# A change to a kernel

A Trainium2 kernel in raw Bass. Each change is traced through the code before it is run; then its result is given, and at the end why.

## The inputs

From the reference program:

~~~python
kernel_name = 'mk_seq_preln_d2_jaxref_r4_9aa738'
~~~

The reference program's inputs, by name, type and shape:

~~~text
L0_attn_x: float32 [4, 512, 512]
L0_attn_W_qkv: float32 [1536, 512]
L0_attn_W_o: float32 [512, 512]
L0_ffn_w1: float32 [1365, 512]
L0_ffn_w3: float32 [1365, 512]
L0_ffn_w2: float32 [512, 1365]
L1_attn_W_xproj: float32 [160, 512]
L1_attn_W_dt: float32 [512, 128]
L1_attn_b_dt: float32 [512]
L1_attn_A_log: float32 [512, 16]
L1_attn_D_param: float32 [512]
L1_ffn_ln1_w: float32 [512]
L1_ffn_ln2_w: float32 [512]
L1_ffn_kv_d_w: float32 [512, 128]
L1_ffn_q_d_w: float32 [512, 128]
L1_ffn_k_u_w: float32 [128, 256]
L1_ffn_v_u_w: float32 [128, 512]
L1_ffn_q_u_w: float32 [128, 256]
L1_ffn_rope_k_w: float32 [512, 256]
L1_ffn_rope_q_w: float32 [128, 256]
L1_ffn_o_w: float32 [512, 512]
L1_ffn_sh_gate: float32 [512, 256]
L1_ffn_sh_up: float32 [512, 256]
L1_ffn_sh_down: float32 [256, 512]
L1_ffn_r_gate: float32 [7, 512, 256]
L1_ffn_r_up: float32 [7, 512, 256]
L1_ffn_r_down: float32 [7, 256, 512]
L1_ffn_router_w: float32 [512, 7]
L1_ffn_router_b: float32 [7]
~~~

## The kernel

This version passes the check below. Parts that the changes do not touch are left out, as marked.

~~~python
from contextlib import ExitStack
import numpy as np
import concourse.bass as bass
from concourse import mybir
F32 = mybir.dt.float32
F32R = mybir.dt.float32r
BF16 = mybir.dt.bfloat16
U32 = mybir.dt.uint32
I32 = mybir.dt.int32
ALU = mybir.AluOpType
ACT = mybir.ActivationFunctionType
AX = mybir.AxisListType
P = 128
B, T, C = 4, 512, 512
NT = T // P
NK = C // P
NH, HD = 16, 32
RD = HD // 2
# ... lines 19 to 22 left out
NS = 16
# ... lines 24 to 32 left out
SCALE = HD ** -0.5
LN_EPS, RMS_EPS, HEAD_EPS = 1e-5, 1e-5, 1.1920929e-07
# ... lines 35 to 38 left out
for _name, _n in (("wo", NK * C), ("wx", NK * RANK), ("wbc", NK * 96), ("wdt", C), ("wkvd", NK * P),
                  ("wqd", NK * P), ("wq", C), ("wk", C // 2), ("wv", C), ("wkr", NK * C // 2),
                  ("wo1", NK * C), ("wr", NK * 8), ("ident", P), ("bdt", NK), ("dpar", NK),
                  ("alog", NK * NS), ("ln1", NK), ("ln2", NK), ("cos", NT * HD), ("sin", NT * HD),
                  ("cosd", NT * 2 * RD), ("sind", NT * 2 * RD), ("rb", 8), ("iota", 8),
                  ("ln2row", C), ("edges", OVER), ("first", 8), ("shift", 8), ("over", OVER)):
    PACK[_name] = (_at, _at + _n)
    _at += _n
NPACK = _at
NLATE = PACK["ident"][0]
NPACKB = NS * P + 4 * P
NU = NH * NT
NP = NH // 2
def stack_of(h, j):
    r = NT + 2 * h + j
    return divmod(r, NT) if r < NG * NT else None
def d_transposes():
    for i in range(NT):
        yield ("stack", 1, 0, i), ("dve", "act")[i % 2]
    for u in range(NU + 2):
        h, i = divmod(u, NT)
        if u < NU and i % 2 == 0 and stack_of(h, i // 2):
            g, t = stack_of(h, i // 2)
            yield ("stack", 1, g, t), ("dve", "act")[t % 2]
        if u >= 2:
            yield ("p", u - 2), ("dve", "act")[(u - 2) % NT >= 2]
T_USES = ([(("norm", 0, i), "act") for i in range(NT)]
          + [(("qk", i, z), ("act", "dve")[z]) for i in range(NT) for z in range(2)]
# ... lines 67 to 73 stand in the diff
T_INDEX = {key: n for n, (key, _) in enumerate(T_USES)}
T_ENGINE = dict(T_USES)
T_COUNT = {key: sum(e == eng for _, e in T_USES[:n + 1]) for n, (key, eng) in enumerate(T_USES)}
T_BANK, T_BEFORE, _held = {}, {}, {}
for _n, (_key, _) in enumerate(T_USES):
    _banks = (0, 1, 5) if _key[0] == "p" or _key[:2] == ("stack", 1) else (0, 1)
    T_BANK[_key] = _banks[_n % len(_banks)]
    T_BEFORE[_key] = _held.get(T_BANK[_key])
    _held[T_BANK[_key]] = _key
def build(nc, x_in, pack_in, packb_in, wqkv_in, tern_in, exp_in, tern_q, xg, yg, out):
    KB = 1024
    base = 16512
    offs = {}
    def region(name, size):
        nonlocal base
        offs[name] = base
        base += size
    def at(name, shape, dtype, reg, off=0):
        return nc.alloc_sbuf_tensor_at(name, shape, dtype, offset=offs[reg] + off)
    region("pack", -(-NPACK * 4 // 32) * 32)
    region("packb", -(-NPACKB * 2 // 32) * 32)
    region("ring", 3 * ESIZE * 4)
# ... lines 96 to 110 left out
    VA = at("VA", [P, NT, NP, 3, HD], F32, "tern")
# ... lines 112 to 119 left out
    MV = small("MV", [P, NT, 2])
    RS = small("RS", [P, NT, 4])
    HALF = small("HALF", [P, 32])
# ... lines 123 to 127 left out
    AN = small("AN", [P, NK * NS])
    AB = small("AB", [P, NK * NS])
# ... lines 130 to 133 left out
    PR = small("PR", [P, NT, 8])
# ... lines 135 to 140 left out
    OH = small("OH", [P, 2, NT, 8])
# ... lines 142 to 156 left out
    XNT = at("XNT", [P, NK, T], F32, "arena", 16 * KB)
# ... lines 158 to 163 left out
    RA = at("RA", [P, T], F32, "arena", 64 * KB)
# ... lines 165 to 167 left out
    AOT = at("AOT", [P, NK, T], F32, "arena", 16 * KB)
# ... lines 169 to 186 left out
    Y = at("Y", [P, NK, T], F32, "arena", 40 * KB)
    DR = at("DR", [P, T], F32, "arena", 48 * KB)
    HC = at("HC", [P, 2, 2, T], F32, "tern")
# ... lines 190 to 215 left out
    def cst(name):
        a, b = PACK[name]
        return pack[:, a:b]
    wo = cst("wo").rearrange("p (k n) -> p k n", k=NK)
    wo1 = cst("wo1").rearrange("p (k n) -> p k n", k=NK)
    wx = cst("wx").rearrange("p (k n) -> p k n", k=NK)
    wbc = cst("wbc").rearrange("p (k n) -> p k n", k=NK)
    wdt = cst("wdt")
    wkvd = cst("wkvd").rearrange("p (k n) -> p k n", k=NK)
    wqd = cst("wqd").rearrange("p (k n) -> p k n", k=NK)
    wq, wk, wv = cst("wq"), cst("wk"), cst("wv")
    wkr = cst("wkr").rearrange("p (k n) -> p k n", k=NK)
    wr = cst("wr").rearrange("p (k n) -> p k n", k=NK)
    ident = cst("ident")
    cos_a = cst("cos").rearrange("p (i d) -> p i d", i=NT)
    sin_a = cst("sin").rearrange("p (i d) -> p i d", i=NT)
    cos_d = cst("cosd").rearrange("p (i s d) -> p i s d", i=NT, s=2)
    sin_d = cst("sind").rearrange("p (i s d) -> p i s d", i=NT, s=2)
    sel = packb[0:96, 0:NS * P].rearrange("p (r n) -> p r n", n=P)
    identb, mask_q, lower, onesb = (packb[:, NS * P + n * P:NS * P + (n + 1) * P] for n in range(4))
# ... lines 236 to 240 left out
    with ExitStack() as ctx:
        ps = ctx.enter_context(nc.psum_tensor("ps", [P, 8, 512], F32))
        sems = []
        def sem(name):
            s = ctx.enter_context(nc.semaphore(name))
            sems.append(s.num)
            return s
        x_loaded = sem("x_loaded")
        const_loaded = sem("const_loaded")
        wqkv_loaded = sem("wqkv_loaded")
        tern_loaded = [sem(f"tern_loaded{j}") for j in range(3)]
        gu_loaded = [sem(f"gu_loaded{j}") for j in range(NR)]
        dn_loaded = [sem(f"dn_loaded{j}") for j in range(NR)]
        xb_loaded = [sem(f"xb_loaded{j}") for j in range(2)]
        y_stored = [sem(f"y_stored{j}") for j in range(2)]
        moved = [sem(f"rows_moved{n}") for n in range(2 * NT)]
        zeros_sent = sem("zeros_sent")
        next_loaded = sem("next_loaded")
        stored = sem("stored")
        quant_stored = [sem(f"quant_stored{j}") for j in range(3)]
        late_loaded = sem("late_loaded")
        masks_loaded = sem("masks_loaded")
        raw_loaded = [sem(f"raw_loaded{j}") for j in range(2)]
        abs_parts = sem("abs_parts")
        abs_sums = sem("abs_sums")
        thr_ready = sem("thr_ready")
        quant_lt = sem("quant_lt")
        quant_ready = sem("quant_ready")
        an_exp = sem("an_exp")
        an_neg = sem("an_neg")
        x_added = sem("x_added")
# ... lines 272 to 277 stand in the diff
        pool_step = sem("pool_step")
        t_full = sem("t_full")
        t_free = {"act": sem("t_free_act"), "dve": sem("t_free_dve")}
        lat_done = sem("lat_done")
        lat_copied = sem("lat_copied")
        qk_done = sem("qk_done")
        v_done = sem("v_done")
        v_copied = sem("v_copied")
        qk_squared = sem("qk_squared")
        rope_parts = sem("rope_parts")
        rope_done = sem("rope_done")
        ss_ready = sem("ss_ready")
        rn_ready = sem("rn_ready")
        rn_recip = sem("rn_recip")
        p_copied = sem("p_copied")
        qn_ready = sem("qn_ready")
        stack_hi = sem("stack_hi")
        stack_ready = sem("stack_ready")
        a_scores = sem("a_scores")
        a_exp = sem("a_exp")
        a_pv = sem("a_pv")
        a_sel = sem("a_sel")
# ... lines 300 to 318 left out
        c_dr = sem("c_dr")
        c_drs = sem("c_drs")
        c_bc = sem("c_bc")
        c_split = sem("c_split")
        c_z = sem("c_z")
        c_abs = sem("c_abs")
        c_exp = sem("c_exp")
        c_ln = sem("c_ln")
        c_rb = sem("c_rb")
        c_bt = sem("c_bt")
        c_bt_out = sem("c_bt_out")
        c_delta = sem("c_delta")
        c_u = sem("c_u")
        c_ut = sem("c_ut")
        c_ut_out = sem("c_ut_out")
        c_ut_first = sem("c_ut_first")
        c_zero = sem("c_zero")
        c_ub = sem("c_ub")
        c_b = sem("c_b")
        c_rowC = sem("c_rowC")
        c_da = sem("c_da")
        ones_set = sem("ones_set")
# ... lines 341 to 346 stand in the diff
        e_sig = sem("e_sig")
        e_step = sem("e_step")
        e_gate = sem("e_gate")
        e_up = sem("e_up")
        e_tanh = sem("e_tanh")
        e_g1 = sem("e_g1")
        e_ge = sem("e_ge")
        e_down = sem("e_down")
        e_acc = sem("e_acc")
        e_comb = sem("e_comb")
        r_mask = sem("r_mask")
        r_count = sem("r_count")
        r_step = sem("r_step")
        r_idx = sem("r_idx")
        r_over = sem("r_over")
        m_x = sem("m_x")
        m_xt = sem("m_xt")
        m_g = sem("m_g")
        m_tanh = sem("m_tanh")
        m_eg = sem("m_eg")
        m_h = sem("m_h")
        m_t = sem("m_t")
# ... lines 369 to 378 left out
        def tile(i):
            return slice(i * P, (i + 1) * P)
        def t_bank(pe, key):
            if T_BEFORE[key]:
                t_emptied(pe, T_BEFORE[key])
            return T_BANK[key]
        def t_emptied(eng, key):
            eng.wait_ge(t_free[T_ENGINE[key]], T_COUNT[key])
        def pe_norm(pe, k, i):
            pe.wait_ge(n_xn, 4 * k + i + 1)
            bank = t_bank(pe, ("norm", k, i))
            for j in range(NK):
                last = pe.transpose(ps[:, bank, tile(j)], (XS[:, i] if k == 4 else XN[:, i % 2])[:, tile(j)], ident)
            last.then_inc(t_full, 1)
        def pe_stack(pe, g, i):
# ... lines 394 to 399 left out
            last.then_inc(t_full, 1)
# ... lines 401 to 407 left out
        def pe_project_D(pe):
            for i in range(NT):
# ... lines 410 to 413 left out
                last.then_inc(t_full, 1)
                if i > 0:
                    t_emptied(pe, ("heads", 1, i - 1))
                    pe_project_tile(pe, wo1, i - 1)
            pe_norm(pe, 4, 0)
            t_emptied(pe, ("heads", 1, NT - 1))
# ... lines 420 to 425 left out
        def pe_A_qkv(pe, i, part):
            for k in range(NK):
                last = pe.matmul(ps[:, 2 + 3 * (i % 2) + part], XNT[:, k, tile(i)],
                                 wqkv[:, k, part * C:(part + 1) * C], start=(k == 0), stop=(k == NK - 1))
            return last
        def pe_A(pe, experts):
# ... lines 432 to 435 left out
            for i in range(NT):
                t_emptied(pe, ("norm", 0, i))
# ... lines 438 to 454 left out
            for z in range(2):
                t_emptied(pe, ("qk", NT - 1, z))
# ... lines 457 to 472 left out
        def pe_A_qk(pe, i):
            pe.wait_ge(qn_ready, i + 1)
            for z in range(2):
# ... lines 476 to 479 left out
                last.then_inc(t_full, 1)
# ... lines 481 to 510 left out
        def pe_B(pe, experts):
# ... lines 512 to 520 left out
            def up(m):
# ... lines 522 to 525 left out
                if m == 0:
                    t_emptied(pe, ("norm", 1, NT - 1))
# ... lines 528 to 553 left out
        def pe_C_prep(pe, experts):
            def low_rank(h):
                half = slice(2 * P * h, 2 * P * (h + 1))
                for k in range(NK):
                    last = pe.matmul(ps[:, 5, half], wx[:, k], XNT[:, k, half], start=(k == 0), stop=(k == NK - 1),
# ... lines 559 to 569 left out
            t_emptied(pe, ("norm", 2, 1))
# ... lines 571 to 575 left out
            t_emptied(pe, ("norm", 2, 3))
# ... lines 577 to 583 left out
            for k in range(NK):
                last = pe.matmul(ps[0:96, 7], wbc[:, k], XNT[:, k], start=(k == 0), stop=(k == NK - 1))
            last.then_inc(c_bc, 1)
            for j in range(NK):
                pe.wait_ge(c_u, j + 1)
# ... lines 589 to 592 left out
                    pe.wait_ge(c_rb, 1)
                    for i in range(NT):
                        last = pe.transpose(ps[:, 5, i * 32:(i + 1) * 32], RB[0:32, tile(i)], ident[0:32, 0:32])
                    last.then_inc(c_bt, 1)
        def pe_C_row(pe, n):
            if n == 0:
                pe.wait_ge(c_split, 6)
                pe.wait_ge(c_ut_out, 1)
            else:
                pe.wait_ge(c_hc, 2 * n)
            pe.matmul(ps[:, 4], sel[:, n], BCS[:], start=True, stop=True).then_inc(c_rowC, 1)
        def ub(n, i):
            return UBO[:, i] if n % 2 else UBE[i // 2][:, i % 2]
        def pe_C_b(pe, u):
            n, q = divmod(u, 2)
            pe.wait_ge(c_ub, NT * (n + 2) if u else NT)
            if u == 0:
                pe.wait_ge(c_ut_first, 2)
            elif u > 1:
                pe.wait_ge(c_scan, u - 1)
            for jj in range(2):
                for i in range(NT):
# ... lines 615 to 621 stand in the diff
                    last = pe.transpose(ps[:, bank, tile(j)], Y[:, j, tile(i)], ident)
                last.then_inc(t_full, 1)
            if experts:
                pe.wait_ge(c_hc, 2 * NS)
                pe.wait_ge(m_y, NB)
                pe.wait_ge(m_ht, NB)
                pe_E_down(pe, 0)
            for i in range(NT):
                pe_norm(pe, 3, i)
# ... lines 631 to 636 stand in the diff
                    last = pe.matmul(ps[:, 2 + n], w[:, k], XNT[:, k], start=(k == 0), stop=(k == NK - 1))
                last.then_inc(lat_done, 1)
            pe.wait_ge(lat_copied, 2)
            if experts:
                pe.wait_ge(e_acc, NT)
            for i in range(NT):
                if i >= 2:
                    pe.wait_ge(rope_parts, 3 * NT + 3 * (i - 1))
                    pe.wait_ge(p_copied, i - 1)
                    pe.wait_ge(v_copied, NT + i - 1)
                b0 = 2 + 3 * (i % 2)
                pe.matmul(ps[:, b0], QD[:, tile(i)], wq, start=True, stop=True)
                pe.matmul(ps[:, b0 + 1, 0:C // 2], KVD[:, tile(i)], wk, start=True, stop=True)
                for k in range(NK):
                    last = pe.matmul(ps[:, b0 + 1, C // 2:C], XNT[:, k, tile(i)], wkr[:, k],
                                     start=(k == 0), stop=(k == NK - 1))
                last.then_inc(qk_done, 1)
                pe.matmul(ps[:, b0 + 2], KVD[:, tile(i)], wv, start=True, stop=True).then_inc(v_done, 1)
            pe.wait_ge(v_copied, 2 * NT)
            pe.wait_ge(ones_set, 1)
            pe.wait_ge(rope_parts, 6 * NT)
# ... lines 658 to 660 left out
            for u in range(NU + 4):
                if u < NU:
                    h, i = divmod(u, NT)
                    g, hh = divmod(h, GH)
                    if i == 0:
                        t_emptied(pe, ("stack", 1, g, NT - 2))
                        t_emptied(pe, ("stack", 1, g, NT - 1))
# ... lines 668 to 676 left out
                if 2 <= u < NU + 2:
# ... lines 678 to 682 left out
                    last.then_inc(t_full, 1)
                if u >= 4:
                    v = u - 4
                    h, i = divmod(v, NT)
                    t_emptied(pe, ("p", v))
# ... lines 688 to 696 left out
        def copy_p(eng, copy, v):
            key = ("p", v)
            eng.wait_ge(t_full, T_INDEX[key] + 1)
# ... lines 700 to 702 left out
            copy(PTD[:, v % 3, 0:n], ps[:, T_BANK[key], 0:n]).then_inc(t_free[T_ENGINE[key]], 1)
# ... lines 704 to 821 left out
        def pe_scan(pe, experts):
# ... lines 823 to 829 left out
            for n in range(NS):
# ... lines 831 to 836 left out
                if n + 1 < NS:
# ... lines 838 to 848 left out
                if n + 1 < NS:
# ... lines 850 to 871 left out
        def v_stats(v, k, i, src):
            v.bn_stats(ST6[:, i], src).then_inc(n_stats, 1)
            v.wait_ge(n_stats, 4 * k + i + 1)
            v.bn_aggr(MV[:, i], ST6[:, i]).then_inc(n_aggr, 1)
        def v_normalize(v, k, i):
            v.wait_ge(n_rstd, 4 * k + i + 1)
            v.wait_ge(n_aggr, 4 * k + i + 1)
            n = T_INDEX["norm", k, i]
            if k == 4:
                v.wait_ge(d_pv, NU)
                v.scalar_tensor_tensor(XS[:, i], ACC[:, i], RS[:, i, 1:2], cst("ln2row"), ALU.mult,
                                       ALU.mult).then_inc(n_xn, 1)
                v.wait_ge(n_xn, 4 * k + i + 1)
                v.tensor_tensor(ACC[:, i], ACC[:, i], X[:, i], ALU.add).then_inc(y_base, 1)
                return
            if i >= 2:
                v.wait_ge(t_full, n - 1)
            elif k:
                v.wait_ge(t_full, T_INDEX["norm", k - 1, i + 2] + 1)
            r = RS[:, i, 3:4] if k == 3 else RS[:, i, 1:2]
            v.tensor_scalar(XN[:, i % 2], X[:, i], MV[:, i, 0:1], r, ALU.subtract, ALU.mult).then_inc(n_xn, 1)
        def v_evac_scaled(v, k, i, dst, w):
            v.wait_ge(t_full, T_INDEX["norm", k, i] + 1)
            v.tensor_tensor(dst[:, :, tile(i)],
                            ps[:, T_BANK["norm", k, i]].rearrange("p (j t) -> p j t", j=NK),
                            w.rearrange("p (j t) -> p j t", t=1).to_broadcast([P, NK, P]),
                            ALU.mult).then_inc(t_free["dve"], 1)
        def evac_stack(eng, copy, s, g, i):
            key = ("stack", s, g, i)
            eng.wait_ge(t_full, T_INDEX[key] + 1)
            if g >= 2:
                eng.wait_ge(d_scores, NT * GH * (g - 1))
            copy(QKS[:, g % 2, :, tile(i)],
                 ps[:, T_BANK[key]].rearrange("p (j t) -> p j t", j=2 * GH)).then_inc(t_free[T_ENGINE[key]], 1)
        def t_copy(eng, copy, key, dst):
            eng.wait_ge(t_full, T_INDEX[key] + 1)
            copy(dst, ps[:, T_BANK[key]].rearrange("p (j t) -> p j t", j=NK)).then_inc(t_free[T_ENGINE[key]], 1)
# ... lines 909 to 919 left out
        def v_A_pair(v, p):
# ... lines 921 to 931 left out
            for h, rows in heads_of(p):
                den = slice(rows.start + 32 - 64 * odd, rows.stop + 32 - 64 * odd)
                ins = v.tensor_tensor(AOT[rows, h // 4], ps[rows, odd], RA[den], ALU.mult)
            ins.then_inc(a_head, 1)
        def v_A(v, experts):
# ... lines 937 to 943 left out
            for i in range(NT + 1):
                if i < NT:
# ... lines 946 to 956 left out
                    v.tensor_reduce(SS[:, i], SQ[:], AX.X, ALU.add).then_inc(ss_ready, 1)
                    v.wait_ge(rope_parts, 3 * (i + 1))
                    v.tensor_tensor(QN[:, i], M1[:], M2[:], ALU.add).then_inc(rope_done, 1)
# ... lines 960 to 979 left out
            if not experts:
                v.wait_ge(abs_parts, 3 * NM)
                v.tensor_reduce(SABS[:], SPART[:], AX.X, ALU.add).then_inc(abs_sums, 1)
# ... lines 983 to 989 left out
            for i in range(NT + 1):
                if i >= NT - 1:
                    v_evac_low(v, i - (NT - 1))
                if i < NT:
                    v.wait_ge(proj_done, i + 1)
                    v.tensor_tensor(X[:, i], X[:, i], ps[:, 2 + i], ALU.add).then_inc(x_added, 1)
# ... lines 996 to 1003 left out
        def v_abs_sums(v, m):
            raw = raw_chunk(v, m)
            for n, c in enumerate(cols):
                v.tensor_reduce(SPART[:, n, m:m + 1], raw[:, c], AX.X, ALU.add,
# ... lines 1008 to 1038 left out
        def v_evac_low(v, i):
            key = ("norm", 1, i)
            v.wait_ge(t_full, T_INDEX[key] + 1)
            v.wait_ge(n_hi, i + 1)
            v.tensor_tensor(XNL[:, :, tile(i)], ps[:, T_BANK[key]].rearrange("p (j t) -> p j t", j=NK),
                            XNH[:, :, tile(i)].bitcast(F32), ALU.subtract).then_inc(t_free["dve"], 1)
        def v_B(v, experts):
# ... lines 1046 to 1049 left out
            for m in range(NM):
# ... lines 1051 to 1053 left out
                v.scalar_tensor_tensor(BG1[:, m % 2], BTH[:, m % 2], 1.0, ps[:, h_bank(m)], ALU.add,
# ... lines 1055 to 1069 left out
            for i in range(NT + 1):
                if i < NT:
                    v.scalar_tensor_tensor(X[:, i], ps[:, 4 + i], THR[:, 7:8], X[:, i], ALU.mult,
                                           ALU.add).then_inc(x_added, 1)
# ... lines 1074 to 1077 left out
        def v_C_prep(v, experts):
# ... lines 1079 to 1084 left out
            def delta(j):
                v.wait_ge(c_ln, j + 1)
                v.scalar_tensor_tensor(DL[:, j], ps[:, z_bank(j)], NBD[:, j:j + 1], U[:, j], ALU.max,
                                       ALU.add).then_inc(c_delta, 1)
                v.wait_ge(c_delta, j + 1)
                v.scalar_tensor_tensor(U[:, j], DL[:, j], cst("bdt")[:, j:j + 1], XNT[:, j], ALU.add,
                                       ALU.mult).then_inc(c_u, 1)
# ... lines 1092 to 1119 left out
        def v_C_scan(v, u):
# ... lines 1121 to 1123 left out
            if u >= 2:
                v.wait_ge(c_hc, u - 1)
            v.tensor_tensor_scan(HS[:, q].rearrange("p j t -> p (j t)"), DA[:, q].rearrange("p j t -> p (j t)"),
                                 ps[:, 2 * q:2 * q + 2].rearrange("p j t -> p (j t)"), 0.0, ALU.mult,
                                 ALU.add).then_inc(c_scan, 1)
        def v_C_out(v, u):
# ... lines 1130 to 1132 left out
            if u >= 4:
                v.wait_ge(c_y, u - 3)
            dst = Y[:, 2 * q:2 * q + 2] if n == 0 else HC[:, q]
            v.tensor_tensor(dst, HS[:, q], ps[:, 4:5, :].to_broadcast([P, 2, T]), ALU.mult).then_inc(c_hc, 1)
# ... lines 1137 to 1140 left out
        def v_E_gate(v, m):
            v.wait_ge(e_tanh, m + 1)
            v.scalar_tensor_tensor(eg(m), eth(m), 1.0, ps[:, e_bank(m, 0)],
                                   ALU.add, ALU.mult).then_inc(e_g1, 1)
# ... lines 1145 to 1148 left out
        def v_E_acc(v, i):
            v.wait_ge(e_down, i + 1)
            v.scalar_tensor_tensor(ACC[:, i], ps[:, e_down_bank(i)], 1.0 / (2 * SCALING), ACC[:, i], ALU.mult,
                                   ALU.add).then_inc(e_acc, 1)
        def v_block(v, b):
# ... lines 1154 to 1156 left out
            v.scalar_tensor_tensor(EGB[:, b % 2], ETB[:, b % 2], 1.0, ps[:, g_bank(b), 0:EI], ALU.add,
# ... lines 1158 to 1162 left out
        def v_combine(v, n):
# ... lines 1164 to 1167 left out
            v.scalar_tensor_tensor(ACC[:, i], gathered(n), WK[:, i, k:k + 1], ACC[:, i], ALU.mult,
                                   ALU.add).then_inc(e_comb, 1)
# ... lines 1170 to 1183 left out
            if b >= 2:
                eng.wait_ge(y_stored[b % 2], 16 * (b // 2))
            copy(YB[:, b % 2], ps[:, d_bank(b)]).then_inc(m_y, 1)
        def v_scan(v, experts):
            for n in range(NS):
                v_C_step(v, 2 * n)
                if experts and 0 <= n - 2 < NB:
                    v_block(v, n - 2)
                v_C_step(v, 2 * n + 1)
            v_C_out(v, 2 * NS - 1)
        def v_experts(v):
            v_route(v)
            v_slots(v)
            v_E_gate(v, 0)
            v_E_up(v, 0)
            v_E_gate(v, 1)
            v_E_up(v, 1)
            for i in range(NT):
                v_E_acc(v, i)
            for b in range(NB):
                v_block(v, b)
# ... lines 1205 to 1214 stand in the diff
                    v.tensor_tensor(X[:, i], X[:, i], ps[:, T_BANK["y", i]], ALU.add).then_inc(t_free["dve"], 1)
                    t_emptied(v, ("y", i))
# ... lines 1217 to 1224 stand in the diff
        def v_D(v, experts):
            for i in range(NT):
                b0 = 2 + 3 * (i % 2)
                v.wait_ge(p_copied, i + 1)
                r = ps[:, b0:b0 + 2, C // 2:C].rearrange("p s (h d) -> p s h d", d=RD)
                if i:
                    v.wait_ge(qn_ready, NT + i)
                m1 = M1[:, :, 0:RD].rearrange("p (s h) d -> p s h d", s=2)
                m2 = M2[:, :, 0:RD].rearrange("p (s h) d -> p s h d", s=2)
                for s in range(2):
                    ins = v.tensor_tensor(m1[:, s], r[:, s], cos_d[:, i, s:s + 1, :].to_broadcast([P, NH, RD]),
                                          ALU.mult)
                ins.then_inc(rope_parts, 1)
                for z in range(2):
                    a, b = z * RD // 2, (1 - z) * RD // 2
                    for s in range(2):
                        ins = v.tensor_tensor(m2[:, s, :, a:a + RD // 2], r[:, s, :, b:b + RD // 2],
                                              sin_d[:, i, s:s + 1, a:a + RD // 2].to_broadcast([P, NH, RD // 2]),
                                              ALU.mult)
                    ins.then_inc(rope_parts, 1)
                v.wait_ge(rope_parts, 3 * NT + 3 * (i + 1))
                v.tensor_tensor(QN[:, i, :, RD:HD], M1[:, :, 0:RD], M2[:, :, 0:RD],
                                ALU.add).then_inc(qn_ready, 1)
            for i in range(NT):
                v_evac_stack(v, 1, 0, i)
            for u in range(NU + 4):
                h, i = divmod(u, NT)
                if u < NU:
                    v.wait_ge(d_scores, u + 1)
                    if u >= 4:
                        v.wait_ge(d_exp, u - 3)
                    v.tensor_reduce(NMX[:, u % 4:u % 4 + 1], ps[:, 2 + u % 3, 0:(i + 1) * P], AX.X, ALU.max,
                                    negate=True).then_inc(d_max, 1)
                    if i % 2 == 0 and stack_of(h, i // 2):
                        v_evac_stack(v, 1, *stack_of(h, i // 2))
                if 2 <= u < NU + 2 and T_ENGINE["p", u - 2] == "dve":
                    copy_p(v, v.tensor_copy, u - 2)
                if h >= 2 and i == 0:
                    v_head(v, h - 2)
                if experts and u >= 30 and u % 4 == 2 and u < 30 + 8 * NT:
                    v_combine(v, (u - 30) // 4)
# ... lines 1266 to 1271 stand in the diff
            for i in range(NT + 1):
                if i < NT:
                    v.wait_ge(proj_done, NT + i + 1)
                    v.wait_ge(y_base, i + 1)
# ... lines 1276 to 1281 stand in the diff
            step = [0]
            def link(ins):
                step[0] += 1
                ins.then_inc(e_step, 1)
                v.wait_ge(e_step, step[0])
            v.wait_ge(e_logit, 1)
            lg = ps[:, r_bank(), 0:8 * NT].rearrange("p (i e) -> p i e", e=8)
            v.tensor_tensor(RT[:], lg, cst("rb").rearrange("p (o e) -> p o e", o=1).to_broadcast([P, NT, 8]),
                            ALU.add).then_inc(e_zb, 1)
            v.wait_ge(e_sig, 1)
            link(v.tensor_scalar(PR[:, :, 0:NR], RT2[:, :, 0:NR], 0.5, 0.5, ALU.mult, ALU.add))
            for i in range(NT):
                ins = v.max(V8[:, i], PR[:, i])
            link(ins)
            for i in range(NT):
                ins = v.max_index(I8[:, i], V8[:, i], PR[:, i])
            link(ins)
            link(v.tensor_copy(IF8[:], I8[:]))
            link(v.tensor_tensor(RSUM[:], V8[:, :, 0], V8[:, :, 1], ALU.add))
            link(v.tensor_scalar(RSUM[:], RSUM[:], 2 * SCALING, None, ALU.mult))
            link(v.reciprocal(RSUM[:], RSUM[:]))
            iota = cst("iota").rearrange("p (o e) -> p o e", o=1).to_broadcast([P, NT, 8])
            for k in range(2):
                ins = v.tensor_tensor(OH[:, k], iota, IF8[:, :, k:k + 1].to_broadcast([P, NT, 8]), ALU.is_equal)
            link(ins)
            v.tensor_tensor(MB[:], OH[:, 0], OH[:, 1], ALU.add).then_inc(r_mask, 1)
            link(v.tensor_tensor(WK[:], V8[:, :, 0:2], RSUM[:].rearrange("p (i o) -> p i o", o=1).to_broadcast([P, NT, 2]),
                                 ALU.mult))
        def v_slots(v):
            step = [0]
            def link(ins):
                step[0] += 1
                ins.then_inc(r_step, 1)
                v.wait_ge(r_step, step[0])
            def row(name, shape, axis):
                return cst(name).rearrange(f"p ({'o n' if axis == 1 else 'n o'}) -> p {'o n' if axis == 1 else 'n o'}",
# ... lines 1318 to 1322 left out
            link(v.tensor_reduce(OV[:], OVC[:], AX.X, ALU.add))
            link(v.tensor_tensor_scan(OVE[:], ONES[:, 0:8], OV[:], 0.0, ALU.mult, ALU.add))
            link(v.tensor_tensor(OVS[:], OVE[:], OV[:], ALU.subtract))
            link(v.tensor_tensor(OVS[:], OVS[:], cst("shift"), ALU.add))
            v.tensor_tensor(CU[:], cum, row("first", [P, NT, 8], 1), ALU.add)
# ... lines 1328 to 1330 left out
            link(v.tensor_tensor(CU[:], CU[:], GEQ[:], ALU.add))
            link(v.tensor_tensor(SLM[:], OH[:], CU[:].rearrange("p (o i) e -> p o i e", o=1).to_broadcast([P, 2, NT, 8]),
                                 ALU.mult))
            link(v.tensor_reduce(SLF[:], SLM[:], AX.X, ALU.add))
# ... lines 1335 to 1338 left out
            link(v.tensor_reduce(EBF[:], EBC[:], AX.X, ALU.add))
            v.tensor_scalar(EBI[:], EBF[:], float(NR - 1), 1.0, ALU.min, ALU.add).then_inc(r_over, 1)
        def s_copy_bank(s, key, dst):
            t_copy(s, s.copy, key, dst)
        def s_tanh(s, m):
            s.wait_ge(e_gate, m + 1)
            s.activation(eth(m), ps[:, e_bank(m, 0)], ACT.Tanh, scale=0.5).then_inc(e_tanh, 1)
        def s_block_tanh(s, b):
# ... lines 1347 to 1349 left out
            s.activation(ETB[:, b % 2], ps[:, g_bank(b), 0:EI], ACT.Tanh, scale=0.5).then_inc(m_tanh, 1)
        def s_route(s):
            s.wait_ge(e_zb, 1)
            s.activation(RT2[:], RT[:], ACT.Tanh, scale=0.5).then_inc(e_sig, 1)
        def s_A(s, experts):
            if experts:
                s_route(s)
            for i in range(NT):
                s_copy_bank(s, ("norm", 0, i), XNT[:, :, tile(i)])
# ... lines 1359 to 1372 left out
            for p in range(NP):
                for unit, (_, col, width) in enumerate(A_UNIT):
# ... lines 1375 to 1377 left out
                    s.activation(PT[:, p % 2, :, col:col + width], ps[:, 2 + 2 * unit:4 + 2 * unit, 0:width], ACT.Exp,
                                 scale=SCALE).then_inc(a_exp, 1)
            if experts:
                s_tanh(s, 0)
        def s_rms(s, i):
            s.wait_ge(ss_ready, i + 1)
            s.activation(SS[:, i], SS[:, i], ACT.Sqrt, scale=1.0 / HD, bias=EPS[:]).then_inc(rn_ready, 1)
        def s_v(s, k, i):
            s.wait_ge(v_done, NT * k + i + 1)
            v = ps[:, 4 + 3 * (i % 2)]
            if k:
                ins = s.copy(V1[:, i, :, 0:HD], v.rearrange("p (h d) -> p h d", d=HD))
            else:
                ins = s.copy(VA[:, i, :, 0::2], v.rearrange("p (h o d) -> p h o d", o=2, d=HD))
            ins.then_inc(v_copied, 1)
        def s_B(s, experts):
            for i in range(NT):
                key = ("norm", 1, i)
                s.wait_ge(t_full, T_INDEX[key] + 1)
                s.copy(XNH[:, :, tile(i)], ps[:, T_BANK[key]].rearrange("p (j t) -> p j t", j=NK)).then_inc(n_hi, 1)
            if not experts:
                s.wait_ge(thr_ready, 5)
            for m in range(NM):
# ... lines 1401 to 1403 left out
                s.activation(BTH[:, m % 2], ps[:, h_bank(m)], ACT.Tanh, scale=THR[:, 6:7]).then_inc(b_tanh, 1)
# ... lines 1405 to 1408 left out
        def s_C_prep(s, experts):
# ... lines 1410 to 1412 left out
            for h in range(2):
                for i in (2 * h, 2 * h + 1):
                    s_copy_bank(s, ("norm", 2, i), XNT[:, :, tile(i)])
                half = slice(2 * P * h, 2 * P * (h + 1))
                s.wait_ge(c_dr, h + 1)
                s.copy(DR[:, half], ps[:, 5, half]).then_inc(c_drs, 1)
            for j in range(NK):
                s.wait_ge(c_z, j + 1)
                s.activation(U[:, j], ps[:, z_bank(j)], ACT.Abs, bias=cst("bdt")[:, j:j + 1]).then_inc(c_abs, 1)
                s.wait_ge(c_abs, j + 1)
                s.activation(U[:, j], U[:, j], ACT.Exp, scale=-1.0).then_inc(c_exp, 1)
                s.wait_ge(c_exp, j + 1)
                s.activation(U[:, j], U[:, j], ACT.Ln, bias=1.0).then_inc(c_ln, 1)
                if j == 2:
# ... lines 1427 to 1429 left out
                    s.wait_ge(c_bc, 1)
                    s.copy(RB[:], ps[0:96, 7]).then_inc(c_rb, 1)
        def s_C_decay(s, u):
# ... lines 1433 to 1438 left out
            for jj in range(2):
                j = 2 * q + jj
                s.activation(DA[:, u % 2, jj, 1:T], DL[:, j, 1:T], ACT.Exp,
                             scale=AN[:, j * NS + n:j * NS + n + 1],
                             bias=AB[:, j * NS + n:j * NS + n + 1]).then_inc(c_da, 1)
        def s_C_ub(s, n, i):
            if n >= 2 and i == 0:
                s.wait_ge(c_b, 2 * (n - 1))
            s.activation(ub(n, i), UT[:, i], ACT.Copy, scale=BT[:, i, n:n + 1]).then_inc(c_ub, 1)
        def s_C_ub_half(s, q):
            half = slice(2 * P * q, 2 * P * (q + 1))
# ... lines 1450 to 1454 left out
            for i in range(NT):
                s.activation(ub(0, i)[:, half], UT[:, i, half], ACT.Copy, scale=BT[:, i, 0:1]).then_inc(c_ub, 1)
        def s_scan(s, experts):
# ... lines 1458 to 1466 left out
            for m in range(1, NS):
                n = m - 1
                done = experts and 0 <= n - 2 < NB
                def ub_part(i):
                    if m + 1 < NS:
# ... lines 1472 to 1487 left out
                block_ht(s, s.copy, NB - 1)
                block_y(s, s.copy, NB - 1)
        def s_experts(s):
            s_route(s)
            for m in range(2):
                s_tanh(s, m)
            xs_all_sent(s)
            s.wait_ge(e_up, 2)
            for b in range(2):
                load_rows(s, b)
            block_xt(s, s.copy, 0)
            load_rows(s, 2)
            for b in range(NB + 1):
                if b + 1 < NB:
                    block_xt(s, s.copy, b + 1)
                if b + 3 < NB:
                    load_rows(s, b + 3)
                if b:
                    block_ht(s, s.copy, b - 1)
                if b < NB:
                    s_block_tanh(s, b)
# ... lines 1509 to 1515 stand in the diff
            s.copy(QD[:], ps[:, 3]).then_inc(lat_copied, 1)
            for i in range(NT):
                b0 = 2 + 3 * (i % 2)
                s.wait_ge(qk_done, NT + i + 1)
                qn = QN[:, i].rearrange("p (s h) d -> p s h d", s=2)
                for z, scale in enumerate((SCALE, 1.0)):
                    ins = s.activation(qn[:, z, :, 0:RD],
                                       ps[:, b0 + z, 0:C // 2].rearrange("p (h d) -> p h d", d=RD),
                                       ACT.Copy, scale=scale)
                ins.then_inc(p_copied, 1)
                s_v(s, 1, i)
            for i in range(NT):
                if T_ENGINE["stack", 1, 0, i] == "act":
                    evac_stack(s, s.copy, 1, 0, i)
            for u in range(NU + 2):
                h, i = divmod(u, NT)
                if u < NU:
                    s.wait_ge(d_max, u + 1)
                    if u >= 3:
                        s.wait_ge(t_full, T_INDEX["p", u - 3] + 1)
                    s.activation(PD[:, u % 3, 0:(i + 1) * P], ps[:, 2 + u % 3, 0:(i + 1) * P], ACT.Exp,
                                 bias=NMX[:, u % 4:u % 4 + 1]).then_inc(d_exp, 1)
                    if i % 2 == 0 and stack_of(h, i // 2) and T_ENGINE[("stack", 1, *stack_of(h, i // 2))] == "act":
                        evac_stack(s, s.copy, 1, *stack_of(h, i // 2))
                if u >= 2 and T_ENGINE["p", u - 2] == "act":
                    copy_p(s, s.copy, u - 2)
            for i in range(NT):
                s_copy_bank(s, ("heads", 1, i), AOT[:, :, tile(i)])
            if experts:
                s.wait_ge(e_comb, 2 * NT)
            for i in range(NT):
                s_copy_bank(s, ("norm", 4, i), XET[:, :, tile(i)])
        def pool_steps(p):
            count = [0]
            def link(ins):
                count[0] += 1
                ins.then_inc(pool_step, 1)
                p.wait_ge(pool_step, count[0])
# ... lines 1554 to 1560 stand in the diff
                p.wait_ge(n_xn, 4 * (k - 1) + i + 1)
# ... lines 1562 to 1582 stand in the diff
                p.wait_ge(p_copied, i + 1)
            else:
                p.wait_ge(t_full, T_INDEX["stack", 1, g - 1, i] + 1)
            for z in range(2):
                st, qn = stack_parts(g, i, z)
                p.tensor_copy(st[:, :, HIGH[z]], qn).then_inc(stack_hi, 1)
            p.wait_ge(stack_hi, 2 * (NT * g + i + 1))
            for z in range(2):
                st, qn = stack_parts(g, i, z)
                p.tensor_tensor(st[:, :, LOW[z]], qn, st[:, :, HIGH[z]].bitcast(F32),
                                ALU.subtract).then_inc(stack_ready, 1)
        def p_A_select(p, n):
            p.wait_ge(a_exp, 3 * (n + 1))
            square = PT[:, n % 2].rearrange("p x (k q) -> p (x k) q", q=P)
            for blocks in (square[:, 7::12], square[:, 0:21:4]):
                ins = p.affine_select(blocks, blocks, [[0, blocks.shape[1]], [1, P]], ALU.is_ge, 0.0, base=0, channel_multiplier=-1)
            ins.then_inc(a_sel, 1)
        def p_scatter(p):
            p.wait_ge(r_idx, 1)
            for i in range(NT):
                for k in range(2):
                    p.indirect_dma_start(xg, bass.IndirectOffsetOnAxis(ap=IDX[:, k, i:i + 1], axis=0), XS[:, i],
# ... lines 1605 to 1612 left out
        def xs_all_sent(eng):
            for n in range(2 * NT):
                eng.wait_ge(moved[n], 16)
        def p_settle(p):
            for n in range(2 * NT):
                p.wait_ge(moved[n], 32)
            p.dma_reset(range(moved[0].num, moved[-1].num + 1))
        def p_A(p, link, experts):
            p.memset(VA[:, :, :, 1], 1.0).then_inc(ones_a, 1)
            for i in range(NT):
                p_rstd(p, link, 0, i)
            if experts:
                p_scatter(p)
            for n in range(NP):
                p_A_select(p, n)
            if not experts:
                for m in range(2):
                    p_below(p, m)
            for i in range(NT):
                p_rstd(p, link, 1, i)
            if not experts:
                for m in range(2, NM):
# ... lines 1635 to 1652 stand in the diff
                    if experts and 1 <= g <= NT and i % 2:
                        p_gather(p, 2 * (g - 1) + i // 2)
            for i in range(NT):
                p_rstd(p, link, 4, i)
        def clear():
            nc.all_engine_barrier(sems_to_clear=range(min(sems), max(sems) + 1))
        def prologue():
            with nc.Block() as block:
                @block.sync
                def _(sp):
                    sp.dma_start(pack[:, NLATE:], pack_in[:, NLATE:]).then_inc(const_loaded, 16)
                    sp.dma_start(X[:], x_rows[0]).then_inc(x_loaded, 16)
                    sp.dma_start(wqkv[:], wqkv_in.rearrange("p (k n) -> p k n", k=NK)).then_inc(wqkv_loaded, 16)
                    sp.wait_ge(x_loaded, 16)
                    sp.wait_ge(wqkv_loaded, 16)
                @block.gpsimd
                def _(p):
                    p.memset(HALF[:], -0.5)
                    p.memset(EPS[:], HEAD_EPS)
                    p.memset(PR[:, :, NR:8], -1.0)
                    p.memset(XS[:], 0.0)
                @block.scalar
                def _(s):
                    s.wait_ge(const_loaded, 16)
                    s.activation(AN[:], cst("alog"), ACT.Exp).then_inc(an_exp, 1)
                @block.vector
                def _(v):
# ... lines 1680 to 1682 left out
                    v.tensor_scalar(NBD[:], cst("bdt"), -1.0, None, ALU.mult)
                    v.wait_ge(an_neg, 1)
                    v.tensor_tensor(AB[:].rearrange("p (j n) -> p j n", j=NK), AN[:].rearrange("p (j n) -> p j n", j=NK),
                                    cst("bdt").rearrange("p (j n) -> p j n", n=1).to_broadcast([P, NK, NS]), ALU.mult)
# ... lines 1687 to 1859 left out
def kernel(**inputs):
# ... lines 1861 to 1881 left out
    cols = {
# ... lines 1883 to 1888 left out
        "bdt": a["L1_attn_b_dt"].reshape(NK, P).T, "dpar": a["L1_attn_D_param"].reshape(NK, P).T,
        "alog": channel_blocks(a["L1_attn_A_log"]), "ln1": a["L1_ffn_ln1_w"].reshape(NK, P).T,
# ... lines 1891 to 1903 left out
    for n in range(NS):
        packb[[NS + n, 32 + NS + n, 64 + NS + n], n * P:(n + 1) * P] = 1.0
    t0 = NS * P
# ... lines 1907 to 1940 left out
~~~

## The check

Each version is built for the chip and then run in the instruction-level simulator with its race detector on. The run must end, and the outputs must be finite and agree with the reference within bounds. A version can fail by a data race, a semaphore race, a deadlock, NaN or inf, wrong values, a read of memory that it has not written, or a refusal by the build. The simulator fills memory that was never written with NaN and refuses most reads of bytes that still belong to an earlier tile. The race detector takes semaphore waits and drains, with what follows from them, as order. Queue order serves between TensorE's matmuls and transposes, except in the row-tile case below; on another engine it does not order a compute instruction's write after an earlier compute instruction's read, whatever the distance. It also counts as data races, when nothing orders them, two engines on one PSUM bank and 32-partition quadrant, reads included; two matmuls from different row tiles of one tiling mode into one bank and quadrant; and two Pool instructions in which different Q7 cores both read or both write the same 16 partitions, the cores being counted from each operand's start partition. A wait on an engine's compute instruction covers its earlier compute instructions. Most reads of SBUF or PSUM bytes last written under another tensor's name are refused, padding included.

## Change 1, to the kernel above

~~~diff
--- before.py
+++ after.py
@@ -67,7 +67,7 @@
           + [(("norm", 1, i), "dve") for i in range(NT)]
           + [(("norm", 2, i), "act") for i in range(NT)]
           + [(("y", i), "dve") for i in range(NT)]
-          + [(("norm", 3, i), "dve") for i in range(NT)]
+          + [(("norm", 3, i), ("act", "dve")[i == NT - 1]) for i in range(NT)]
           + list(d_transposes())
           + [(("heads", 1, i), "act") for i in range(NT)]
           + [(("norm", 4, i), "act") for i in range(NT)])
@@ -272,6 +272,8 @@
         n_stats = sem("n_stats")
         n_aggr = sem("n_aggr")
         n_rstd = sem("n_rstd")
+        n_base = sem("n_base")
+        n_square = sem("n_square")
         n_xn = sem("n_xn")
         n_hi = sem("n_hi")
         y_base = sem("y_base")
@@ -341,6 +343,8 @@
         c_scan = sem("c_scan")
         c_hc = sem("c_hc")
         c_y = sem("c_y")
+        c_xd = sem("c_xd")
+        c_xy = sem("c_xy")
         c_yt = sem("c_yt")
         e_logit = sem("e_logit")
         e_zb = sem("e_zb")
@@ -615,7 +619,8 @@
                     last = pe.transpose(ps[:, 2 * q + jj, tile(i)], ub(n, i)[:, tile(2 * q + jj)], ident)
             last.then_inc(c_b, 1)
         def pe_C_out(pe, experts):
-            pe.wait_ge(c_yt, NK)
+            pe.wait_ge(c_y, 2 * NS - 3)
+            pe.wait_ge(c_yt, 1)
             for i in range(NT):
                 bank = t_bank(pe, ("y", i))
                 for j in range(NK):
@@ -631,6 +636,7 @@
                 if experts and i != 2:
                     pe_E_down(pe, i + 1 if i < 2 else i)
         def pe_D(pe, experts):
+            t_emptied(pe, ("norm", 3, NT - 2))
             t_emptied(pe, ("norm", 3, NT - 1))
             for n, w in enumerate((wkvd, wqd)):
                 for k in range(NK):
@@ -1205,10 +1211,9 @@
             for n in range(2 * NT):
                 v_combine(v, n)
         def v_C_end(v, experts):
-            for j in range(NK):
-                v.wait_ge(c_y, 2 * NS - 3 + j // 2)
-                v.scalar_tensor_tensor(Y[:, j], XNT[:, j], cst("dpar")[:, j:j + 1], Y[:, j], ALU.mult,
-                                       ALU.add).then_inc(c_yt, 1)
+            v.wait_ge(c_hc, 2 * NS)
+            v.wait_ge(c_y, 2 * NS - 4)
+            v.tensor_tensor(Y[:, 2:4], Y[:, 2:4], HC[:, 1], ALU.add).then_inc(c_yt, 1)
             for i in range(NT + 1):
                 if i < NT:
                     v.wait_ge(t_full, T_INDEX["y", i] + 1)
@@ -1217,8 +1222,7 @@
                     v_stats(v, 3, i, X[:, i])
                 if i:
                     v_normalize(v, 3, i - 1)
-            for i in range(NT):
-                v_evac_scaled(v, 3, i, XNT, cst("ln1"))
+            v_evac_scaled(v, 3, NT - 1, XNT, cst("ln1"))
             if experts:
                 for i in range(NT):
                     v_E_acc(v, i)
@@ -1266,6 +1270,7 @@
             v_head(v, NH - 1)
             if experts:
                 v.wait_ge(stored, 16)
+            v.wait_ge(n_base, NT)
             for i in range(NT):
                 v.tensor_scalar(ACC[:, i], X[:, i], MV[:, i, 0:1], RS[:, i, 1:2], ALU.subtract,
                                 ALU.mult).then_inc(y_base, 1)
@@ -1276,6 +1281,9 @@
                     v.tensor_tensor(ACC[:, i], ACC[:, i], ps[:, 2 + i], ALU.add).then_inc(x_added, 1)
                     v.wait_ge(x_added, 2 * NT + i + 1)
                     v_stats(v, 4, i, ACC[:, i])
+                    v.wait_ge(n_aggr, 4 * NT + i + 1)
+                    v.scalar_tensor_tensor(RS[:, i, 0:1], MV[:, i, 0:1], MV[:, i, 0:1], MV[:, i, 1:2], ALU.mult,
+                                           ALU.add).then_inc(n_square, 1)
                 if i:
                     v_normalize(v, 4, i - 1)
         def v_route(v):
@@ -1509,7 +1517,15 @@
                 if b:
                     block_y(s, s.copy, b - 1)
                     store_rows(s, b - 1)
+        def s_C_end(s):
+            for i in range(NT - 1):
+                s.wait_ge(t_full, T_INDEX["norm", 3, i] + 1)
+                for j in range(NK):
+                    ins = s.activation(XNT[:, j, tile(i)], ps[:, T_BANK["norm", 3, i], tile(j)], ACT.Copy,
+                                       scale=cst("ln1")[:, j:j + 1])
+                ins.then_inc(t_free["act"], 1)
         def s_D(s, experts):
+            s_C_end(s)
             s.wait_ge(lat_done, 1)
             s.copy(KVD[:], ps[:, 2]).then_inc(lat_copied, 1)
             s.wait_ge(lat_done, 2)
@@ -1554,7 +1570,7 @@
             return link
         def p_rstd(p, link, k, i):
             p.wait_ge(n_aggr, 4 * k + i + 1)
-            mean, var = MV[:, i, 0:1], MV[:, i, 1:2]
+            var = MV[:, i, 1:2]
             r = [RS[:, i, j:j + 1] for j in range(4)]
             half = HALF[:, 0:1]
             if k and i < NT:
@@ -1562,21 +1578,19 @@
                 if k == 4:
                     p.wait_ge(y_base, i + 1)
             if k == 4:
-                link(p.tensor_tensor(r[0], mean, mean, ALU.mult))
-                link(p.tensor_tensor(r[0], r[0], var, ALU.add))
-                link(p.tensor_scalar(r[0], r[0], RMS_EPS, None, ALU.add))
+                p.wait_ge(n_square, i + 1)
+                link(p.tensor_scalar(r[2], r[0], RMS_EPS, None, ALU.add))
+                p.tensor_tensor(r[1], r[2], half, ALU.pow).then_inc(n_rstd, 1)
+                return
+            if k < 3:
+                link(p.tensor_scalar(r[0], var, LN_EPS, None, ALU.add))
                 p.tensor_tensor(r[1], r[0], half, ALU.pow).then_inc(n_rstd, 1)
                 return
-            link(p.tensor_scalar(r[0], var, LN_EPS, None, ALU.add))
-            if k < 3:
-                p.tensor_tensor(r[1], r[0], half, ALU.pow).then_inc(n_rstd, 1)
-                return
-            link(p.tensor_tensor(r[1], r[0], half, ALU.pow))
-            link(p.tensor_tensor(r[2], r[1], r[1], ALU.mult))
-            link(p.tensor_tensor(r[2], r[2], var, ALU.mult))
-            link(p.tensor_scalar(r[2], r[2], RMS_EPS, None, ALU.add))
-            link(p.tensor_tensor(r[2], r[2], half, ALU.pow))
-            p.tensor_tensor(r[3], r[1], r[2], ALU.mult).then_inc(n_rstd, 1)
+            link(p.tensor_scalar(r[2], var, 1.0 + RMS_EPS, LN_EPS * RMS_EPS, ALU.mult, ALU.add))
+            p.tensor_tensor(r[3], r[2], half, ALU.pow).then_inc(n_rstd, 1)
+        def p_base(p, link, i):
+            link(p.tensor_scalar(RS[:, i, 0:1], MV[:, i, 1:2], LN_EPS, None, ALU.add))
+            p.tensor_tensor(RS[:, i, 1:2], RS[:, i, 0:1], HALF[:, 0:1], ALU.pow).then_inc(n_base, 1)
         def p_stack(p, g, i):
             if g == 0:
                 p.wait_ge(qn_ready, NT + i + 1)
@@ -1635,18 +1649,34 @@
                     p_below(p, m)
         def p_C(p, experts):
             p_split(p, experts)
-            for u in range(2, 2 * NS):
+            for u in range(2, 2 * NS - 1):
                 q = u % 2
+                y = Y[:, 2 * q:2 * q + 2]
                 p.wait_ge(c_hc, u + 1)
                 if u >= 4:
                     p.wait_ge(c_y, u - 3)
-                y = Y[:, 2 * q:2 * q + 2]
+                if u in (22, 23):
+                    p.wait_ge(c_xy, q + 1)
                 p.tensor_tensor(y, y, HC[:, q], ALU.add).then_inc(c_y, 1)
+                if u in (8, 10, 12, 14):
+                    j = u // 2 - 4
+                    if j == 0:
+                        p.wait_ge(c_u, NK)
+                        p.wait_ge(c_bc, 1)
+                    p.tensor_scalar(XNT[:, j], XNT[:, j], cst("dpar")[:, j:j + 1], None, ALU.mult).then_inc(c_xd, 1)
+                if u in (20, 22):
+                    q = u // 2 - 10
+                    y = Y[:, 2 * q:2 * q + 2]
+                    p.wait_ge(c_xd, 2 * q + 2)
+                    p.wait_ge(c_y, u - 1 - q)
+                    p.tensor_tensor(y, y, XNT[:, 2 * q:2 * q + 2], ALU.add).then_inc(c_xy, 1)
             p.wait_ge(c_ub, NT * (NS + 1))
             p.memset(V1[:, :, :, HD:HD + 1], 1.0).then_inc(ones_set, 1)
         def p_D(p, link, experts):
             for i in range(NT):
                 p_rstd(p, link, 3, i)
+            for i in range(NT):
+                p_base(p, link, i)
             for g in range(NG):
                 for i in range(NT):
                     p_stack(p, g, i)
~~~

### Trace

1. Hunks in order.
 - T_USES: `("norm", 3, 0..2)` move to act, 3 stays dve; this touches T_ENGINE and T_COUNT.
 - New semaphores: `n_base`, `n_square`, `c_xd`, `c_xy`.
 - `pe_C_out` waits `c_y >= 29` and `c_yt >= 1` instead of `c_yt >= 4`.
 - `pe_D` waits on both norm-3 users.
 - `v_C_end`: four multiply-adds become one add of `HC[:, 1]` into `Y[:, 2:4]`, and one XNT evacuation remains.
 - `v_D`: a wait on `n_base`, and `RS[:, i, 0:1]` written by VectorE.
 - `s_C_end`: ScalarE scales PSUM tiles 0..2 into XNT.
 - `p_rstd` is shortened; `p_base` is new.
 - `p_C`: the loop ends at u=30, with four in-place XNT products and two XNT adds into Y.

2. Transpose slots. The printed list gives norm0 4, qk 8, norm1 4, norm2 4, y 4, so y is 20..23 and norm3 24..27, in banks 0,1,0,1. Norm3 tile 0 needs y tile 2 emptied (dve), and tile 2 needs norm3 tile 0 emptied (act). `t_emptied` looks up T_ENGINE, so it follows the move. ScalarE increments in T_USES order: norm2 in `s_C_prep`, norm3 in `s_C_end`, then the stacks. VectorE: y 0..3, norm3 tile 3, stacks. Index 28 uses bank 1 after norm3 tile 3 (dve); index 30 uses bank 0 after norm3 tile 2 (act). The counts agree, and no bank is written while its reader is open.

3. Do `pe_D` reads of XNT see all four tiles? `t_emptied(("norm", 3, NT - 2))` is the third act increment of the group and covers tiles 0 and 1, being later on the same engine. `t_emptied(("norm", 3, NT - 1))` covers VectorE's tile. Closed.

4. `c_y` counts. u=2 gives 1, u=29 gives 28, u=30 gives 29. `pe_C_out` asks 29, which is reachable. `v_C_end` asks 28, which is u=29, the last Pool addition to `Y[:, 2:4]`. VectorE's u=31 output already asks `c_y >= 28`. Printed lines hold no remaining wait for 30. Waits in the omitted lines cannot be judged.

5. Last odd addition. `v_C_out(v, 31)` writes `HC[:, 1]` as increment 32; `v.wait_ge(c_hc, 2 * NS)` orders it before the read. Both inputs are full-partition SBUF operands, so they share a start quadrant. PE reads `Y[:, 0:2]` after Pool's 29 and `Y[:, 2:4]` after `c_yt`. Nothing is added twice, since Pool no longer runs u=31.

6. D term, first products. At u=8, j=0, Pool waits `c_u >= 4` and `c_bc >= 1`, then overwrites `XNT[:, 0]`. Readers of XNT: VectorE's `U` products, covered by `c_u`; PE low rank and `wbc` matmuls, covered by `c_bc`, which sits on the last `wbc` matmul. ScalarE wrote XNT; `c_bc` follows `t_emptied(pe, ("norm", 2, 3))`. u=10, 12, 14 handle j=1..3. `c_xd` reaches 4.

7. D term, additions. u=20: q=0, waits `c_xd >= 2` and `c_y >= 19`, which is u=20's own write of `Y[:, 0:2]`. u=22: q=1, waits `c_xd >= 4` and `c_y >= 20`, which is u=21's write of `Y[:, 2:4]`. Does the next addition see them? u=22 waits `c_xy >= 1` (done at u=20); u=23 waits `c_xy >= 2` (done at u=22). u=24 on writes Y after `c_y >= 21`, which is u=22's addition. The rebinding of `q` and `y` inside the branch occurs after use and both are reset on the next trip. All operands of these Pool products and additions begin at partition 0, so each core stays on its own partitions. The sum is Y plus XNT times dpar, as before.

8. XNT overwritten by two engines. ScalarE's first write waits for norm3 tile 0 in PSUM. That chain runs back through `n_xn`, VectorE's X update, the y transpose and PE's `c_y >= 29`, which covers the u=22 addition. VectorE's tile 3 write follows its own `c_y >= 28`, also later than u=22. Tiles are disjoint. Each ScalarE copy reads `ps[:, bank, tile(j)]` with ln1 column j; a per-partition scale on Copy already serves `s_C_ub`.

9. PSUM reuse after the weaker `c_yt`. Y transposes write banks 0 and 1, used by scan 30. `c_yt` comes from a VectorE instruction after all scans and outputs, so it covers them, bank 4 too.

10. V1 memset. It previously followed `c_hc >= 32`, now `c_hc >= 31`, plus `c_ub >= 68`. V1's placement is left out. `v_scan` calls `v_C_out(v, 2 * NS - 1)` after the last `v_C_step`; the step's body is left out, so whether output 30 follows scan 31 is not printed. Only an alias of V1 with buffers still read late in the scan could hurt; the kept `c_ub` wait points to UT. No printed line shows a fault.

11. Norm statistics at k=3. Old: r times 1/sqrt(var·r² + R), with r² = 1/(var+L). This equals 1/sqrt(var(1+R) + L·R), the new expression. Pool writes slots 2 and 3 after `n_xn >= 4*2+i+1`. `v_normalize` reads slot 3 at k=3, which is written.

12. `p_base` writes slots 0 and 1. Their k=2 readers are ordered by that same `n_xn` wait in the preceding `p_rstd`. MV still holds layer-3 statistics, because VectorE's next `bn_aggr` comes after `v.wait_ge(n_base, NT)`. The `y_base` line then reads slot 1 as 1/sqrt(var+L), matching the old value. `link` waits between the two instructions, so slot 0 is settled.

13. VectorE writes slot 0 in `v_D`: Pool's pow read is covered by `n_base`, and the own `bn_aggr` by `n_aggr >= 4*NT+i+1`. The value is mean·mean + var. Pool waits `n_square`, writes slot 2, links, and writes slot 1. Could slot 2 still be read by the k=3 pow? `n_xn >= 13+i` follows `n_rstd`, so no. Slot 1's base reader is covered by `y_base >= i+1`.

14. Deadlock. `p_base` needs only completed Pool work, and `n_base` blocks VectorE on that alone. ScalarE in `s_C_end` waits for norm3 transposes, which need VectorE normalizations and ScalarE's own emptying of tile 0, in order. The expert down steps between them have unseen banks and waits; their VectorE reader still follows tile 3. No cycle appears.

15. Forecast. Nothing printed fails. The riskiest new access is Pool's in-place XNT product, closed by `p.wait_ge(c_u, NK)` and `p.wait_ge(c_bc, 1)`; the later XNT overwrite is closed by `pe.wait_ge(c_y, 2 * NS - 3)`. The residual risk lies in V1's unseen placement and omitted waits. A pass is expected.

Verdict before the run: it passes the check (chance of passing: 82 in 100).

### Result

The version passed the check. It also gave the right result on a Trainium2 chip.

## Why change 1 passed

A near version failed with a data race:

~~~text
RaceCondition: Single-core race (core 0)
READ(Y_127) without proper synchronization with prior op WRITE(Y_127) which is Pool instruction #114, but this READ is only synchronized with Pool instructions through #113.
Prior Instruction I-4782 :  PL TensorTensor wait:S[c_y]>=19 out=[dt.float32@Y_127_set:[[2048, 128], [1, 1024]]] in=[dt.float32@Y_127_set:[[2048, 128], [1, 1024]], dt.float32@XNT_97_set:[[2048, 128], [1, 1024]]] op=AluOpType.add  update:S[c_xy]++1
[cut]
~~~

From that version to this one:

~~~diff
--- before.py
+++ after.py
@@ -1656,5 +1656,5 @@
                 if u >= 4:
                     p.wait_ge(c_y, u - 3)
-                if u in (24, 25):
+                if u in (22, 23):
                     p.wait_ge(c_xy, q + 1)
                 p.tensor_tensor(y, y, HC[:, q], ALU.add).then_inc(c_y, 1)
~~~

The change was most easily broken where Pool updates `Y` by two routes: the running sum `p.tensor_tensor(y, y, HC[:, q], ALU.add)` counted by `c_y`, and the new `XNT` term counted by `c_xy`.

At u=20 the running add raises `c_y` to 19. The `XNT` add waits for that 19, rewrites `Y[:, 0:2]` and raises `c_xy` to 1. At u=22 the running add reads `Y[:, 0:2]` again, but its `c_y` wait is u - 3 = 19, which is met before the `XNT` add. Only `if u in (22, 23): p.wait_ge(c_xy, q + 1)` orders the two: `c_xy` 1 at u=22, and 2 at u=23 for `Y[:, 2:4]`.

The near version had that wait at 24 and 25. Its message names the prior write as Pool #114, with `wait:S[c_y]>=19` and `S[c_xy]++1`, and says the read is ordered only through #113. #114 is the `XNT` add of u=20. The message does not name the reader; it is likely the running add of u=22.

The rule comes from the check and the message: on Pool, queue order is no substitute for a semaphore wait. At u=24 the `c_y` wait is 21, the add of u=22, so the near version's wait came too late to help.

The trace in hindsight. The forecast was right. Step 7 decided it: it asked whether the next addition sees the `XNT` term and closed this with "u=22 waits `c_xy >= 1`" and "u=23 waits `c_xy >= 2`", the lines the near version had moved. Step 15 instead called the in-place `XNT` product the riskiest access; the near run shows the `c_xy` wait to be load-bearing too.

Steps 4, 10 and 14 rested partly on left-out lines, and step 10's "points to UT" for V1's placement is a guess. The pass settles for the simulator the doubts about omitted `c_y` waits, V1's earlier memset and the expert waits; the chip run shows a right result but does not prove each ordering.

To carry over. When a second in-place update with its own semaphore is put into a Pool accumulation loop, find the very next access to the same slice and check that its wait value covers the new update, not just the old counter.
